# A change to a kernel

A Trainium2 kernel in raw Bass. Each change is traced through the code before it is run; then its result is given, and at the end why.

## The inputs

The reference program's inputs, by name, type and shape:

~~~text
x: float32 [32, 256, 256]
condB_t: float32 [32]
itok_B_34_63: int32 [32]
fside_Bx16xSxS_0: float32 [32, 16, 256, 256]
condB_dt: float32 [32]
condB_gatescore: float32 [32]
mask_Bx1xSxS_bk0: bool [32, 1, 256, 256]
L0_cond_W1: float32 [128, 512]
L0_cond_b1: float32 [512]
L0_cond_W2: float32 [512, 512]
L0_cond_b2: float32 [512]
L0_cond_Wsc: float32 [512, 256]
L0_cond_bsc: float32 [256]
L0_cond_Wsh: float32 [512, 256]
L0_cond_bsh: float32 [256]
L0_cond_gamma: float32 [256, 256]
L0_cond_beta: float32 [256, 256]
L0_cond_W_in: float32 [256, 256]
L0_cond_b_in: float32 [256]
L0_cond_W_out: float32 [256, 256]
L0_cond_b_out: float32 [256]
L1_cond_W_ada: float32 [256, 512]
L1_cond_b_ada: float32 [512]
L1_cond_Wq: float32 [256, 256]
L1_cond_bq: float32 [256]
L1_cond_Wk: float32 [256, 256]
L1_cond_bk: float32 [256]
L1_cond_Wv: float32 [256, 256]
L1_cond_bv: float32 [256]
L1_cond_Wo: float32 [256, 256]
L1_cond_bo: float32 [256]
L1_cond_W1: float32 [256, 1024]
L1_cond_b1: float32 [1024]
L1_cond_W2: float32 [1024, 256]
L1_cond_b2: float32 [256]
L1_cond_g2: float32 [256]
L1_cond_beta2: float32 [256]
L2_cond_A_grid: float32 [2, 256, 256]
L2_cond_B_grid: float32 [3, 256, 256]
L3_cond_Wq: float32 [256, 256]
L3_cond_bq: float32 [256]
L3_cond_Wk: float32 [256, 256]
L3_cond_bk: float32 [256]
L3_cond_Wv: float32 [256, 256]
L3_cond_bv: float32 [256]
L3_cond_Wo: float32 [256, 256]
L3_cond_bo: float32 [256]
L3_cond_W1: float32 [256, 1024]
L3_cond_b1: float32 [1024]
L3_cond_W2: float32 [1024, 256]
L3_cond_b2: float32 [256]
L3_cond_gamma1: float32 [256]
L3_cond_beta1: float32 [256]
L3_cond_gamma2: float32 [256]
L3_cond_beta2: float32 [256]
~~~

## The kernel

This version passes the check below. Parts that the changes do not touch are left out, as marked.

~~~python
import math
from contextlib import ExitStack
import numpy as np
import concourse.bass as bass
from concourse import mybir
F32 = mybir.dt.float32
F32R = mybir.dt.float32r
BF16 = mybir.dt.bfloat16
FP16 = mybir.dt.float16
U8 = mybir.dt.uint8
I32 = mybir.dt.int32
ALU = mybir.AluOpType
ACT = mybir.ActivationFunctionType
AX = mybir.AxisListType
NEG = -1.0e30
EPS = 1e-5
COLS = {}
_n = 0
for _name, _k in (("b_in", 2), ("bq1", 2), ("bk1", 2), ("bf1", 8), ("bq3", 2), ("bk3", 2), ("bf3", 8),
                  ("g2", 2), ("beta2", 2), ("ga1", 2), ("be1", 2), ("ga2", 2), ("be2", 2),
                  ("c1", 4), ("c2", 4), ("csc", 2), ("csh", 2), ("ada", 4),
                  ("fr0", 1), ("ph0", 1), ("pi0", 1), ("fr1", 1)):
    COLS[_name] = (_n, _n + _k)
    _n += _k
NCOL = _n
ROWS = {n: i for i, n in enumerate(("b_out", "bv1", "bo1", "b21", "bv3", "bo3", "b23"))}
SQUARE = {n: 8192 + 512 * i for i, n in enumerate(("W_in", "W_out", "o1", "o3", "q1", "k1", "v1", "q3", "k3", "v3"))}
class Engine:
    def __init__(self, eng, new_sem, name, cost, signal):
        self.eng, self.new_sem, self.name, self.cost, self.signal = eng, new_sem, name, cost, signal
        self.table = None
        self.seen = {}
        self.sem, self.count, self.n_sems = None, 0, 0
        self.at = 0.0
    def wait(self, tokens):
        for sem, value, _ in tokens:
            if self.seen.get(sem.name, 0) < value:
                self.seen[sem.name] = value
                self.eng.wait_ge(sem, value)
    def when(self, tokens, cost):
        self.at = max([self.at, *(x[2] for x in tokens)]) + cost
        return self.at
    def __call__(self, tokens, fn, cost=None, table=None):
        self.wait(tokens)
        cost = self.cost if cost is None else cost
        if table not in (None, self.table):
            self.table, cost = table, cost + 1.28
        if self.sem is None or self.count >= 4000:
            self.sem, self.count = self.new_sem(f"s_{self.name}{self.n_sems}"), 0
            self.n_sems += 1
        self.count += 1
        fn(self.eng).then_inc(self.sem, 1)
        return (self.sem, self.count, self.when(tokens, cost) + self.signal)
    def go(self, tokens, fn, cost=None, table=None):
        yield max([0.0, *(x[2] for x in tokens)]), self
        return self(tokens, fn, cost, table)
    def send(self, tokens, slot, out, in_, more=False):
        yield max([0.0, *(x[2] for x in tokens)]), self
        return self.dma(tokens, slot, out, in_, more)
    def dma(self, tokens, slot, out, in_, more=False):
        self.wait(tokens if more else [*tokens, (slot[0], slot[1], 0.0)])
        slot[1] += 16
        self.eng.dma_start(out, in_).then_inc(slot[0], 16)
        return (slot[0], slot[1], self.when(tokens, self.cost) + 2.0)
class Buf:
    def __init__(self, t):
        self.t, self.free = t, []
class Ring:
    def __init__(self, tensors):
        self.bufs = [Buf(t) for t in tensors]
    def get(self):
        while not self.bufs:
            yield None
        return self.bufs.pop(0)
    def get_all(self, n):
        while len(self.bufs) < n:
            yield None
        return [self.bufs.pop(0) for _ in range(n)]
    def put(self, buf, tokens):
        buf.free = list(tokens)
        self.bufs.append(buf)
class Shared(Ring):
    def __init__(self, tensors, most):
        super().__init__(tensors)
        self.most, self.oldest, self.held, self.owner = most, 0, {}, {}
    def get(self, b):
        while not self.bufs or b != self.oldest and len(self.bufs) - 1 < self.most - self.held.get(self.oldest, 0):
            yield None
        buf = self.bufs.pop(0)
        self.held[b] = self.held.get(b, 0) + 1
        assert self.held[b] <= self.most
        self.owner[id(buf)] = b
        return buf
    def put(self, buf, tokens):
        self.held[self.owner[id(buf)]] -= 1
        super().put(buf, tokens)
def build(nc, A, OUT, scr, NB=32, NS=4):
    ctx = ExitStack()
    with ctx:
        def sb(name, shape, dt=F32):
            return ctx.enter_context(nc.sbuf_tensor(name, shape, dt))
        def sem(name):
            return ctx.enter_context(nc.semaphore(name))
        def slot(name):
            return [sem(name), 0]
        PE, DV, AC, PL, SP = (Engine(e, sem, n, c, s) for e, n, c, s in (
# ... lines 107 to 117 left out
        caus = sb("caus", [128, 256])
# ... lines 119 to 121 left out
        MU = sb("MU", [128, 512], U8)
        MN = sb("MN", [128, 512], BF16)
        identb = sb("identb", [128, 128], BF16)
        BT = [sb(f"BT{i}", [128, 1024]) for i in range(3)]
        Qs = [sb(f"Qs{i}", [128, 512], F32R) for i in range(3)]
        Ks = [sb(f"Ks{i}", [128, 1024], F32R) for i in range(3)]
        U = Shared([sb(f"U{i}", [128, 512]) for i in range(24)], 8)
        R = Ring([sb(f"R{i}", [128, 512], F32R) for i in range(8)])
        SM = Ring([sb(f"SM{i}", [128, 16]) for i in range(8)])
        PB = Ring([sb(f"PB{i}", [128, 512]) for i in range(4)])
        PH = Ring([sb(f"PH{i}", [128, 512], FP16) for i in range(4)])
        PO = Ring([sb(f"PO{i}", [128, 512], FP16) for i in range(4)])
        VP = Ring([sb(f"VP{i}", [128, 2 * 16 * 52], BF16) for i in range(2)])
        mx = [sb(f"mx{i}", [128, 64]) for i in range(2)]
        RD = Ring([sb(f"RD{i}", [128, 128]) for i in range(2)])
        bank = [ctx.enter_context(nc.psum_tensor(f"bank{i}", [128, 512], F32)) for i in range(8)]
        LB, SB_, TB, VB = Ring(bank[0:3]), Ring(bank[3:5]), Ring(bank[5:7]), Ring(bank[7:8])
# ... lines 139 to 147 left out
        def col(name, i=0):
            a = COLS[name][0] + i
            return cols[:, a:a + 1]
        def row(name):
            return rows[:, ROWS[name] * 256:ROWS[name] * 256 + 256]
        def row2(name):
            return row(name).unsqueeze(1).broadcast_to([128, 2, 256])
        def v2(t):
            return t[:, :].rearrange("p (a n) -> p a n", a=2)
        def f32(t):
            return t[:, :].bitcast(F32)
        def wide(v):
            return v.unsqueeze(1).broadcast_to([128, 2, 256])
        t_id0 = PL([], lambda e: e.memset(ident[:, :], 0.0))
        t_c0 = PL([], lambda e: e.memset(caus[:, :], 0.0))
        t_id = PL([t_id0], lambda e: e.affine_select(out=ident[:, :], in_=ident[:, :], compare_op=ALU.not_equal,
                                                     fill=1.0, base=0, pattern=[[-1, 128]], channel_multiplier=1))
        t_caus = PL([t_c0], lambda e: e.affine_select(out=caus[:, 128:256], in_=caus[:, 128:256],
                                                      compare_op=ALU.is_ge, fill=NEG, base=0,
                                                      pattern=[[-1, 128]], channel_multiplier=1))
# ... lines 168 to 181 left out
        def run(g):
            try:
                while True:
                    next(g)
            except StopIteration as e:
                return e.value
# ... lines 188 to 204 left out
        def half_silu(z, t_z, out):
            h = run(U.get(0))
            n = z.shape[-1]
            t = AC([t_z] + h.free, lambda e: e.activation(h.t[:, 0:n], z, ACT.Tanh))
            t = DV([t], lambda e: e.scalar_tensor_tensor(out=out, in0=h.t[:, 0:n], scalar=1.0, in1=z,
                                                         op0=ALU.add, op1=ALU.mult))
            U.put(h, [t])
            return t
# ... lines 213 to 236 left out
        def small_lin(waits, n_out, n_k, weight, rhs, evac):
            b = run(LB.get())
            for m in range(n_out):
                def mm(e, m=m):
                    for k in range(n_k):
                        last = e.matmul(b.t[:, m * 32:m * 32 + 32], weight(k, m), rhs(k),
                                        start=(k == 0), stop=(k == n_k - 1))
                    return last
                t = PE(waits + b.free, mm)
            t = evac(b.t, t)
            LB.put(b, [t])
            return t
        def evac_half(name, n, dst, plus):
            def go(ps, t):
                for m in range(n):
                    t2 = DV([t, t_cols], lambda e, m=m: e.tensor_scalar(dst[:, m, :], ps[:, m * 32:m * 32 + 32],
                                                                        col(name, m), plus, ALU.add, ALU.mult))
                return t2
            return go
# ... lines 256 to 273 left out
        b_ = run(LB.get())
        def mm(e):
            for k in range(2):
                last = e.matmul(b_.t[0:32, :], hc[:, 8 + k, :], CWA[:, k * 512:k * 512 + 512],
                                start=(k == 0), stop=(k == 1))
            return last
        t_cond = PE([t, t_cw] + b_.free, mm)
        t = DV([t_cond, t_ab0], lambda e: e.tensor_tensor(adar[:, :], b_.t[0:32, :], adab[:, :], ALU.add))
        LB.put(b_, [t])
        t = DV([t], lambda e: e.tensor_scalar(adar[:, 0:256], adar[:, 0:256], 1.0, None, ALU.add))
        t_scr = SP.dma([t], d_scr, scr[:, :], adar[:, :])
        for x in PB.bufs:
            x.free = [t_scr]
        t_x = {}
        def load_x():
            for b in range(NB):
                while b > state["started"] + 1:
                    yield None
                xt = yield from U.get(b)
                xn = yield from U.get(b)
                ab = yield from U.get(b)
                s = d_x[b % 2]
                yield from SP.send(xt.free + xn.free, s, xt.t[:, :], A["xT"][b])
                t = yield from SP.send([], s, xn.t[:, :], A["x"][b], True)
                t2 = yield from SP.send([t_scr] + ab.free, d_ab[b % 2], ab.t[:, :], scr[b, :].unsqueeze(0).broadcast_to([128, 512]))
                t_x[b] = (xt, xn, ab, t, t2)
        SP.dma([], d_cst[3], gT[:, :], A["gT"])
        t_gb = SP.dma([], d_cst[3], bT[:, :], A["bT"], True)
        t_rows = SP.dma([], d_cst[4], rows[:, :], A["rows"].unsqueeze(0).broadcast_to([128, len(ROWS) * 256]))
        s = [run(U.get(0)) for _ in range(2)]
        for i in range(2):
# ... lines 305 to 320 left out
        t = SP.dma(w, d_cst[5], ce[:, 0:48], A["edge"], True)
        t_cf = DV([t], lambda e: e.tensor_tensor(cP[:, :], b1[:, :], a1[:, :], ALU.subtract))
        t_cf = DV([t_cf], lambda e: e.tensor_scalar(cP[:, :], cP[:, :], 0.5, None, ALU.mult))
        t_cf = DV([t], lambda e: e.tensor_tensor(cM[:, :], b1[:, :], a1[:, :], ALU.add))
# ... lines 325 to 327 left out
        def edges(t, base):
            v = t[:, :].rearrange("p (a n) -> p a n", a=2)
            return [v[:, :, 252 * i:252 * i + 4] for i in range(2)]
        def e4(t, i):
            return t.rearrange("p (a i j) -> p a i j", a=2, i=2)[:, :, i, :]
# ... lines 333 to 340 left out
        def several(b, n):
            got = []
            for _ in range(n):
                got.append((yield from U.get(b)))
            return got
        def lin_T(name, X, waits):
            b = yield from LB.get()
            a = SQUARE[name]
            def mm(e):
                for m in range(2):
                    for k in range(2):
                        w = Wf[:, a + k * 256 + m * 128:a + k * 256 + m * 128 + 128]
                        last = e.matmul(b.t[:, m * 256:m * 256 + 256], w, X.t[:, k * 256:k * 256 + 256],
                                        start=(k == 0), stop=(k == 1))
                return last
            return b, (yield from PE.go(waits + [t_wf] + b.free, mm, 1.9))
        def lin_N(name, X, waits):
            b = yield from LB.get()
            a = SQUARE[name]
            def mm(e):
                for m in range(2):
                    for k in range(2):
                        x = X.t[:, k * 256 + m * 128:k * 256 + m * 128 + 128]
                        last = e.matmul(b.t[:, m * 256:m * 256 + 256], x, Wf[:, a + k * 256:a + k * 256 + 256],
                                        start=(k == 0), stop=(k == 1))
                return last
            return b, (yield from PE.go(waits + [t_wf] + b.free, mm, 1.9))
        def split(src, t_src, H, L):
            th = yield from AC.go([t_src] + H.free, lambda e: e.activation(H.t[:, :], src, ACT.Copy))
            tl = yield from PL.go([t_src, th] + L.free,
                                  lambda e: e.tensor_tensor(L.t[:, :], src, f32(H.t), ALU.subtract))
            return tl
        def turn(x, t_x):
            b = yield from LB.get()
            def mm(e):
                for d in range(2):
                    for s in range(2):
                        last = e.transpose(b.t[:, d * 256 + s * 128:d * 256 + s * 128 + 128],
                                           x[:, s * 256 + d * 128:s * 256 + d * 128 + 128], ident[:, :])
                return last
            return b, (yield from PE.go([t_x, t_id] + b.free, mm, 0.45))
        def rstd(v, out, t_v):
            t = yield from PL.go([t_v], lambda e: e.tensor_scalar(out, v, EPS, 1.0, ALU.add, ALU.mult), 0.15)
            return (yield from PL.go([t, t_mh], lambda e: e.tensor_tensor(out, out, mh[:, 0:out.shape[-1]], ALU.pow), 0.57))
        def norm_tokens(x, t_x, out, w_out):
            m = yield from SM.get()
            st, mv, rs = m.t[:, 0:12], m.t[:, 12:16], None
            for s in range(2):
                t = yield from DV.go([t_x] + m.free, lambda e, s=s: e.bn_stats(st[:, s * 6:s * 6 + 6], x[:, s * 256:s * 256 + 256]), 0.35)
            for s in range(2):
                t2 = yield from DV.go([t], lambda e, s=s: e.bn_aggr(mv[:, s * 2:s * 2 + 2], st[:, s * 6:s * 6 + 6]), 0.1)
            t = yield from rstd(mv[:, 1:4:2], st[:, 0:2], t2)
            for s in range(2):
                t3 = yield from DV.go([t] + w_out, lambda e, s=s: e.tensor_scalar(
                    out[:, s * 256:s * 256 + 256], x[:, s * 256:s * 256 + 256], mv[:, 2 * s:2 * s + 1],
                    st[:, s:s + 1], ALU.subtract, ALU.mult), 0.2)
            SM.put(m, [t3])
            return t3
        def norm_all(x, t_x, b, release):
            u = yield from U.get(b)
            h = yield from U.get(b)
            m = yield from SM.get()
            st, mv, g, v, rs = m.t[:, 0:6], m.t[:, 6:8], m.t[:, 8:10], m.t[:, 10:11], m.t[:, 11:12]
            t = yield from DV.go([t_x] + m.free, lambda e: e.bn_stats(st, x[:, :]))
            t = yield from DV.go([t], lambda e: e.bn_aggr(mv, st), 0.1)
            t = yield from DV.go([t], lambda e: e.scalar_tensor_tensor(out=mv[:, 1:2], in0=mv[:, 0:1], scalar=mv[:, 0:1],
                                                         in1=mv[:, 1:2], op0=ALU.mult, op1=ALU.add), 0.1)
            k = yield from LB.get()
            t = yield from PE.go([t, t_ones] + k.free, lambda e: e.matmul(k.t[:, 0:2], ones[:, :], mv, start=True, stop=True), 0.45)
            t = yield from DV.go([t], lambda e: e.tensor_copy(g, k.t[:, 0:2]), 0.15)
            LB.put(k, [t])
            t = yield from DV.go([t], lambda e: e.scalar_tensor_tensor(out=v, in0=g[:, 0:1], scalar=g[:, 0:1], in1=g[:, 1:2],
                                                         op0=ALU.mult, op1=ALU.subtract), 0.1)
            t = yield from DV.go([t], lambda e: e.tensor_scalar(v, v, -1.0, None, ALU.mult), 0.1)
            t_rs = yield from rstd(v, rs, t)
            t = yield from DV.go([t, t_gb] + u.free, lambda e: e.scalar_tensor_tensor(
                out=u.t[:, :], in0=x[:, :], scalar=g[:, 0:1], in1=gT[:, :], op0=ALU.subtract, op1=ALU.mult))
            release(t)
            t = yield from DV.go([t, t_rs], lambda e: e.scalar_tensor_tensor(
                out=u.t[:, :], in0=u.t[:, :], scalar=rs, in1=bT[:, :], op0=ALU.mult, op1=ALU.add))
            SM.put(m, [t])
            for d in range(2):
                t2 = yield from DV.go([t, t_hs, t_hb], lambda e, d=d: e.tensor_scalar(
                    u.t[:, d * 256:d * 256 + 256], u.t[:, d * 256:d * 256 + 256], hs[:, d, b:b + 1],
                    hb[:, d, b:b + 1], ALU.mult, ALU.add), 0.2)
            t = yield from AC.go([t2] + h.free, lambda e: e.activation(h.t[:, :], u.t[:, :], ACT.Tanh), None, "exp")
            t = yield from DV.go([t], lambda e: e.scalar_tensor_tensor(out=u.t[:, :], in0=h.t[:, :], scalar=1.0, in1=u.t[:, :],
                                                         op0=ALU.add, op1=ALU.mult))
            U.put(h, [t])
            return u, t
        live, done = [], set()
        def add(rank, generator):
            live.append([rank, None, generator])
        n_st = len(Qs)
        state = {"n": 0, "stage": [0, 0, 0, 0], "bt": {}, "mx": [[], []], "mn": [], "mu": [], "stacked": 0,
                 "st": [list(t_kz) for _ in Qs], "btfree": [[], [], []], "turn": 0, "started": -1}
        def load_biases():
            for n in range(8 * NB):
                b, j, i = n // 8, n % 8, n % 3
                while state["btfree"][i] is None:
                    yield None
                t = yield from SP.send(state["btfree"][i], d_bt[i], BT[i][:, :], A["bias"][b, j])
                state["btfree"][i] = None
                if j == 0:
                    while state["mn"] is None:
                        yield None
                    tm = yield from SP.send(state["mu"], d_m, MU[:, :], A["mask"][b])
                    state["mu"] = [(yield from PL.go([tm] + state["mn"], lambda e: e.tensor_scalar(MN[:, :], MU[:, :], NEG, 0.0,
                                                                                   ALU.mult, ALU.add), 0.8))]
                    state["mn"] = None
                state["bt"][n] = t
        def heads(x, b, ctx_, V, Qt, Kt, waits):
            causal = x == 3
            if not causal:
                state["turn"] = b + 1
            number = state["n"]
            state["n"] += 1
            mxt, mx_i = mx[number % 2], number % 2
            t_q, t_k, t_v = waits
            stacks = {}
            pairs = [(j, et) for j in range(4) for et in range(2)]
            def stack():
                for j in range(4):
                    i = state["stacked"] % n_st
                    while state["st"][i] is None:
                        yield None
                    state["stacked"] += 1
                    w, state["st"][i] = [t_q, t_k] + state["st"][i], None
                    r = slice(32 * j, 32 * j + 32)
                    q3 = lambda t: t.rearrange("p (a n) -> p a n", a=2)
                    for c, src in enumerate((Qt[0], Qt[1], Qt[0])):
                        t = yield from SP.send(w, d_st[i], f32(Qs[i])[32 * c:32 * c + 32, :], f32(src.t)[r, :], c > 0)
                    for c, src in enumerate((Kt[0], Kt[0], Kt[1])):
                        for h in range(2):
                            p, s = 32 * c + 16 * h, 32 * j + 16 * h
                            t = yield from SP.send(w, d_st[i], q3(f32(Ks[i]))[p:p + 16, :, 256 * h:256 * h + 256],
                                       q3(f32(src.t))[s:s + 16, :, :], True)
                    stacks[j] = (t, i)
                for r in (*Qt, *Kt):
                    R.put(r, [x[0] for x in stacks.values()])
            scores, turned, last_exp = {}, {}, []
            pv = {}
            def stage1(n):
                j, et = pairs[n]
                t_st, i = stacks[j]
                k2 = Ks[i][0:96, et * 512:et * 512 + 512]
                P = []
                if not causal:
                    nb = 8 * b + 2 * j + et
                    while nb not in state["bt"]:
                        yield None
                    bt, t_b = BT[nb % 3], state["bt"].pop(nb)
                for q in range(2):
                    sbk = yield from SB_.get()
                    pb = yield from PB.get()
                    w = 128 if causal and q == 0 else 256
                    rhs = k2.rearrange("p (h k) -> p h k", h=2)[:, :, 0:w]
                    def mm(e, q=q, sbk=sbk, rhs=rhs, w=w):
                        o = sbk.t[:, 0:2 * w].rearrange("p (h k) -> p h k", h=2)
                        last = e.matmul(o, Qs[i][0:96, et * 256 + q * 128:et * 256 + q * 128 + 128], rhs,
                                        start=True, stop=causal)
                        if not causal:
                            mask = MN[:, q * 256:q * 256 + 256].unsqueeze(1).broadcast_to([128, 2, 256])
                            last = e.matmul(o, identb[:, :], mask, start=False, stop=True)
                        return last
                    t = yield from PE.go([t_st] + ([] if causal else state["mu"]) + sbk.free, mm, 0.22 if causal else 0.44)
                    te, tms = [], []
                    for h in range(2):
                        c = 4 * n + 2 * q + h
                        if causal:
                            bias, tb = (caus[:, 128:256] if q == 0 else caus[:, :]), t_caus
                        else:
                            bias, tb = bt[:, q * 512 + h * 256:q * 512 + h * 256 + 256], t_b
                        o = pb.t[:, h * 256:h * 256 + w]
                        tm = yield from DV.go([t, tb] + pb.free + state["mx"][mx_i], lambda e, o=o, sbk=sbk, h=h, w=w, bias=bias, c=c:
                                e.tensor_tensor_reduce(o, sbk.t[:, h * w:h * w + w], bias, -1.0, 3.0e38,
                                                       ALU.add, ALU.min, mxt[:, c:c + 1]), 0.35)
                        tms.append((tm, o, c))
                    SB_.put(sbk, [tm])
                    for tm_, o, c in tms:
                        te.append((yield from AC.go([tm_], lambda e, o=o, c=c: e.activation(
                            o, o, ACT.Exp, scale=-1.0, bias=mxt[:, c:c + 1]), 0.37, "exp")))
                    P.append((pb, te))
                    last_exp.append(te[-1])
                    if q == 1:
                        if et == 1:
                            state["st"][i] = [t]
                        if not causal:
                            state["btfree"][nb % 3] = [tm]
                            if n == 7:
                                state["mn"] = [t]
                scores[n] = P
            def stage2(n):
                P = scores.pop(n)
                out = []
                for h in range(2):
                    tb = yield from TB.get()
                    ph = yield from PH.get()
                    po = yield from PO.get()
                    blocks = [(0, 0), (0, 1), (1, 1)] if causal else [(0, 0), (0, 1), (1, 0), (1, 1)]
                    def mm(e, h=h, tb=tb, blocks=blocks):
                        for c, (k, q) in enumerate(blocks):
                            last = e.transpose(tb.t[:, c * 128:c * 128 + 128],
                                               P[q][0].t[:, h * 256 + k * 128:h * 256 + k * 128 + 128], ident[:, :])
                        return last
                    t = yield from PE.go([P[0][1][h], P[1][1][h], t_id] + tb.free, mm, 0.11 * len(blocks))
                    w = 128 * len(blocks)
                    th = yield from AC.go([t] + ph.free, lambda e, tb=tb, ph=ph, w=w: e.activation(ph.t[:, 0:w], tb.t[:, 0:w],
                                                                                     ACT.Copy), 0.44 if not causal else 0.36)
                    tl = yield from DV.go([th] + po.free, lambda e, tb=tb, ph=ph, po=po, w=w: e.tensor_tensor(
                        po.t[:, 0:w], tb.t[:, 0:w], ph.t[:, 0:w], ALU.subtract), 0.6 if not causal else 0.47)
                    TB.put(tb, [tl])
                    out.append((ph, po, th, tl, blocks))
                for pb, _ in P:
                    PB.put(pb, [t])
                turned[n] = out
            def stage3(n):
                j, et = pairs[n]
                if et == 0:
                    pv["b"] = yield from VB.get()
                vb = pv["b"]
                for h, (ph, po, th, tl, blocks) in enumerate(turned.pop(n)):
                    head = 8 * et + 2 * j + h
                    def mm(e, h=h, ph=ph, po=po, blocks=blocks, head=head):
                        for q in range(2):
                            ks = [(c, k) for c, (k, qq) in enumerate(blocks) if qq == q]
                            o = (q * 4 + et * 2 + h) * 64
                            for i, (c, k) in enumerate(ks):
                                vv = V.t[:, (k * 16 + head) * 52:(k * 16 + head) * 52 + 49]
                                e.matmul(vb.t[:, o:o + 49], ph.t[:, c * 128:c * 128 + 128], vv,
                                         start=(i == 0), stop=False)
                                last = e.matmul(vb.t[:, o:o + 49], po.t[:, c * 128:c * 128 + 128], vv,
                                                start=False, stop=(i == len(ks) - 1))
                        return last
                    t = yield from PE.go([th, tl, t_v] + vb.free, mm, 0.04 * 2 * len(blocks))
                    PH.put(ph, [t])
                    PO.put(po, [t])
                if et == 1:
                    m = yield from SM.get()
                    u = yield from RD.get()
                    pvv = vb.t[:, :].rearrange("p (g c) -> p g c", c=64)
                    t1 = yield from DV.go([t] + m.free, lambda e: e.reciprocal(m.t[:, 0:8].unsqueeze(2), pvv[:, :, 48:49]), 0.12)
                    red = u.t[:, 0:128].rearrange("p (g d) -> p g d", d=16)
                    t2 = yield from DV.go([t] + u.free, lambda e: e.tensor_reduce(
                        red, pvv[:, :, 0:48].rearrange("p g (k d) -> p g d k", k=3), AX.X, ALU.add), 0.47)
                    VB.put(vb, [t1, t2])
                    o = ctx_.t[:, :].rearrange("p (a c) -> p a c", a=4)[:, :, 32 * j:32 * j + 32]\
                        .rearrange("p a (h d) -> p a h d", h=2)
                    t3 = yield from DV.go([t1, t2] + ctx_.free, lambda e: e.tensor_tensor(
                        o, u.t[:, 0:128].rearrange("p (a h d) -> p a h d", a=4, h=2),
                        m.t[:, 0:8].rearrange("p (a h) -> p a h", a=4).unsqueeze(3).broadcast_to([128, 4, 2, 16]),
                        ALU.mult), 0.2)
                    SM.put(m, [t3])
                    RD.put(u, [t3])
                    pv["t"] = t3
            def in_turn(k, stage, ready):
                while state["stage"][k] != number:
                    yield None
                for n in range(len(pairs)):
                    while not ready(n):
                        yield None
                    yield from stage(n)
                if k == 1:
                    state["mx"][mx_i] = last_exp[-1:]
                state["stage"][k] += 1
            def stack_in_turn():
                while state["stage"][0] != number:
                    yield None
                yield from stack()
                state["stage"][0] += 1
            add(0, stack_in_turn())
            add(1, in_turn(1, stage1, lambda n: pairs[n][0] in stacks))
            add(1, in_turn(2, stage2, lambda n: n in scores))
            add(1, in_turn(3, stage3, lambda n: n in turned))
            while state["stage"][3] <= number:
                yield None
            VP.put(V, [pv["t"]])
            return ctx_, pv["t"]
        def qkv(x, b, h, t_h):
            while x == 1 and state["turn"] != b:
                yield None
            ctx_ = yield from U.get(b)
            us = yield from several(b, 2)
            V = yield from VP.get()
            rs = yield from R.get_all(4)
            res, toks = [], []
            for i, (name, sc) in enumerate((("q", 0.25), ("k", 1.0))):
                u, hi, lo = us[i], rs[2 * i], rs[2 * i + 1]
                k, t = yield from lin_T(f"{name}{x}", h, [t_h])
                for m in range(2):
                    t2 = yield from DV.go([t, t_cols] + u.free, lambda e, m=m: e.tensor_scalar(
                        u.t[:, m * 256:m * 256 + 256], k.t[:, m * 256:m * 256 + 256], col(f"b{name}{x}", m), sc,
                        ALU.add, ALU.mult), 0.35)
                LB.put(k, [t2])
                t3 = yield from split(u.t[:, :], t2, hi, lo)
                res.append((hi, lo))
                toks.append(t3)
            U.put(us[1], [toks[1]])
            k, t = yield from lin_N(f"v{x}", h, [t_h])
# ... lines 640 to 643 left out
            for s in range(2):
                vs = V.t[:, s * 832:s * 832 + 832].rearrange("p (h c) -> p h c", c=52)
                us = u.t[:, s * 256:s * 256 + 256].rearrange("p (h d) -> p h d", d=16)
                ta = yield from AC.go([t2] + V.free, lambda e, vs=vs, us=us: e.activation(vs[:, :, 0:16], us, ACT.Copy), 0.31)
                tb = yield from PL.go([ta], lambda e, vs=vs, us=us: e.tensor_tensor(us, us, vs[:, :, 0:16], ALU.subtract), 0.63)
                tc = yield from AC.go([tb], lambda e, vs=vs, us=us: e.activation(vs[:, :, 16:32], us, ACT.Copy), 0.31)
                td = yield from PL.go([tc], lambda e, vs=vs, us=us: e.tensor_tensor(vs[:, :, 32:48], us, vs[:, :, 16:32],
                                                                      ALU.subtract), 0.63)
            U.put(u, [td])
            return ctx_, V, res[0], res[1], (toks[0], toks[1], td)
        def proj_out(b, name, c, t_c, res, t_res):
            h = yield from U.get(b)
            k, t = yield from turn(c.t, t_c)
            U.put(c, [t])
            t = yield from AC.go([t] + h.free, lambda e: e.activation(h.t[:, :], k.t[:, :], ACT.Copy))
            LB.put(k, [t])
            k, t = yield from lin_N(name, h, [t])
            U.put(h, [t])
            t = yield from DV.go([t, t_res], lambda e: e.tensor_tensor(res.t[:, :], k.t[:, :], res.t[:, :], ALU.add))
            LB.put(k, [t])
            return t
        def ffn(x, b, h, t_h, w1, w2, bias):
            act, ts = (yield from several(b, 4)), []
            us = yield from several(b, 2 if x == 1 else 0)
            for g in range(4):
                k, a = (yield from LB.get()), act[g]
                def mm(e):
                    for f in range(2):
                        for d in range(2):
                            c = w1 * 2048 + d * 1024 + (2 * g + f) * 128
                            last = e.matmul(k.t[:, f * 256:f * 256 + 256], Wf[:, c:c + 128],
                                            h.t[:, d * 256:d * 256 + 256], start=(d == 0), stop=(d == 1))
                    return last
                t = yield from PE.go([t_h, t_wf] + k.free, mm, 1.9)
                for f in range(2):
                    t2 = yield from AC.go([t, t_cols] + a.free, lambda e, f=f: e.activation(
                        a.t[:, f * 256:f * 256 + 256], k.t[:, f * 256:f * 256 + 256], ACT.Identity,
                        scale=0.5 if x == 1 else 1.0, bias=col(bias, 2 * g + f)), 0.35)
                LB.put(k, [t2])
                ts.append(t2)
            U.put(h, [t])
            for g in range(4):
                a = act[g]
                if x == 1:
                    u = us[g % 2]
                    t = yield from AC.go([ts[g]] + u.free, lambda e: e.activation(u.t[:, :], a.t[:, :], ACT.Tanh,
                                                                                  scale=1.702), None, "exp")
                    ts[g] = yield from DV.go([t], lambda e: e.scalar_tensor_tensor(
                        out=a.t[:, :], in0=u.t[:, :], scalar=1.0, in1=a.t[:, :], op0=ALU.add, op1=ALU.mult))
                    u.free = [ts[g]]
                elif g == 0:
                    ts[0] = yield from AC.go(ts, lambda e: e.activation(a.t[:, :], a.t[:, :], ACT.Gelu), None, "gelu")
                else:
                    ts[g] = AC([ts[g]], lambda e: e.activation(a.t[:, :], a.t[:, :], ACT.Gelu), None, "gelu")
            for u in us:
                U.put(u, u.free)
            acc = yield from LB.get()
            for g in range(4):
                a = act[g]
                def mm(e):
                    for f in range(2):
                        for q in range(2):
                            c = w2 * 2048 + (2 * g + f) * 256
                            last = e.matmul(acc.t[:, q * 256:q * 256 + 256],
                                            a.t[:, f * 256 + q * 128:f * 256 + q * 128 + 128], Wf[:, c:c + 256],
                                            start=(g == 0 and f == 0 and q == 0), stop=(g == 3 and f == 1),
                                            skip_group_check=True)
                    return last
                t = yield from PE.go([ts[g], t_wf] + acc.free, mm, 1.9)
                U.put(a, [t])
            return acc, t
        def scaled_turn(b, x, t_x, gn, bn):
            h = yield from U.get(b)
            k, t = yield from turn(x.t, t_x)
            U.put(x, [t])
            for d in range(2):
                t2 = yield from AC.go([t, t_cols] + h.free, lambda e, d=d: e.activation(
                    h.t[:, d * 256:d * 256 + 256], k.t[:, d * 256:d * 256 + 256], ACT.Identity,
                    scale=col(gn, d), bias=col(bn, d)), 0.36)
            LB.put(k, [t2])
            return h, t2
        def stream(b):
            state["started"] = b
            while b not in t_x:
                yield None
            xt, xn, ab, t_in, t_ab = t_x.pop(b)
            u, t = yield from norm_all(xt.t, t_in, b, lambda t: U.put(xt, [t]))
            t_xb = yield from PL.go([t_in, t_rows], lambda e: e.tensor_tensor(v2(xn.t), v2(xn.t), row2("b_out"), ALU.add))
# ... lines 732 to 734 left out
            for m in range(2):
                t2 = yield from AC.go([t, t_cols] + y.free, lambda e, m=m: e.activation(
                    y.t[:, m * 256:m * 256 + 256], k.t[:, m * 256:m * 256 + 256], ACT.Identity, bias=col("b_in", m)),
                    0.4)
            LB.put(k, [t2])
# ... lines 740 to 750 left out
            k, t2 = yield from turn(x1.t, t)
            th = yield from AC.go([t2] + h.free, lambda e: e.activation(h.t[:, :], k.t[:, :], ACT.Copy))
            LB.put(k, [th])
            t_r = yield from PL.go([t, t2, t_rows], lambda e: e.tensor_tensor(v2(x1.t), v2(x1.t), row2("bo1"), ALU.add))
            w = yield from qkv(1, b, h, th)
            c, t = yield from heads(1, b, *w)
            t3 = yield from proj_out(b, "o1", c, t, x1, t_r)
# ... lines 758 to 765 left out
            def inner(x, a, z):
                return v2(x)[:, :, a:z]
# ... lines 768 to 774 left out
            def edge(coef, out, t_out):
                ts = []
                for q in range(2):
                    ev = e4(s.t[:, 0:16], q)
                    ta = yield from DV.go([t_f, t_cf] + s.free, lambda e, q=q, ev=ev: e.tensor_tensor(ev, edges(f.t, 0)[q],
                                                                                  e4(coef[:, :], q), ALU.mult))
                    ts.append((yield from DV.go([ta, t_out], lambda e, q=q, ev=ev: e.tensor_reduce(
                        v2(out)[:, :, 255 * q:255 * q + 1], ev.unsqueeze(2), AX.X, ALU.add))))
                return ts
# ... lines 784 to 791 left out
            t_w1 = yield from DV.go([t_h] + w1.free, lambda e: e.tensor_tensor(inner(w1.t, 1, 255), inner(p.t, 2, 256),
                                                                 inner(p.t, 0, 254), ALU.subtract))
            t_we = yield from edge(eg, w1.t, t_re[1])
            SM.put(s, t_we)
            t_w1 = yield from DV.go([t_a, t_w1] + t_we, lambda e: e.tensor_tensor(w1.t[:, :], w1.t[:, :], m.t[:, :], ALU.subtract))
            U.put(m, [t_w1])
            t_w2 = yield from PL.go([t_f, t_w1], lambda e: e.tensor_tensor(p.t[:, :], f.t[:, :], cB0[:, :], ALU.mult))
            H1, L1, H2, L2 = yield from R.get_all(4)
            ta = yield from split(w1.t[:, :], t_w1, H1, L1)
            U.put(w1, [ta])
            tb = yield from split(p.t[:, :], t_w2, H2, L2)
            U.put(p, [tb])
            k = yield from LB.get()
            def mm(e):
                for q in range(2):
                    n = 0
                    for a, hl in ((0, (H1, L1)), (1, (H2, L2))):
                        for w in hl:
                            for kt in range(2):
                                last = e.matmul(k.t[:, q * 256:q * 256 + 256],
                                                Gm[:, a * 512 + kt * 256 + q * 128:a * 512 + kt * 256 + q * 128 + 128],
                                                w.t[:, kt * 256:kt * 256 + 256], start=(n == 0), stop=(n == 7))
                                n += 1
                return last
# ... lines 816 to 845 left out
        def batches(first):
            for b in range(first, NB, NS):
                yield from stream(b)
# ... lines 849 to 878 left out
        SP.wait([(x[0], x[1], 0.0) for x in (*d_out, d_scr)])
def _tiles(a, p=128):
    k = a.shape[0] // p
    return np.ascontiguousarray(a.reshape(k, p, a.shape[1]).transpose(1, 0, 2)).reshape(p, -1)
def _cols(v):
    return v.reshape(-1, 128).T
def _layout(i):
# ... lines 886 to 900 left out
    G = np.zeros((256, 256), f)
# ... lines 902 to 910 left out
    B = i["x"].shape[0]
    grid = lambda a: np.ascontiguousarray(a.reshape(-1, 2, 128, 256).transpose(0, 2, 1, 3)).reshape(-1, 128, 512)
    flip = lambda a: np.ascontiguousarray(a.transpose(1, 0).reshape(2, 128, 256).transpose(1, 0, 2)).reshape(128, 512)
# ... lines 914 to 937 left out
def kernel(**inputs):
# ... lines 939 to 941 left out
    B = arrays["in_x"].shape[0]
    nc = bacc.Bacc("TRN2", target_bir_lowering=False, num_devices=1)
    A = {n[3:]: nc.dram_tensor(n, a.shape, mybir.dt.from_np(a.dtype), kind="ExternalInput").ap()
         for n, a in arrays.items()}
    out = nc.dram_tensor("out_0", (B, 128, 512), F32, kind="ExternalOutput").ap()
    scr = nc.dram_tensor("ada_rows", (32, 512), F32, kind="Internal").ap()
# ... lines 948 to 952 left out
~~~

## The check

Each version is built for the chip and then run in the instruction-level simulator with its race detector on. The run must end, and the outputs must be finite and agree with the reference within bounds. A version can fail by a data race, a semaphore race, a deadlock, NaN or inf, wrong values, a read of memory that it has not written, or a refusal by the build. The simulator fills memory that was never written with NaN and refuses most reads of bytes that still belong to an earlier tile. The race detector takes semaphore waits and drains, with what follows from them, as order. Queue order serves between TensorE's matmuls and transposes, except in the row-tile case below; on another engine it does not order a compute instruction's write after an earlier compute instruction's read, whatever the distance. It also counts as data races, when nothing orders them, two engines on one PSUM bank and 32-partition quadrant, reads included; two matmuls from different row tiles of one tiling mode into one bank and quadrant; and two Pool instructions in which different Q7 cores both read or both write the same 16 partitions, the cores being counted from each operand's start partition. A wait on an engine's compute instruction covers its earlier compute instructions. Most reads of SBUF or PSUM bytes last written under another tensor's name are refused, padding included.

## Change 1, to the kernel above

~~~diff
--- before.py
+++ after.py
@@ -432,7 +432,7 @@
         def add(rank, generator):
             live.append([rank, None, generator])
         n_st = len(Qs)
-        state = {"n": 0, "stage": [0, 0, 0, 0], "bt": {}, "mx": [[], []], "mn": [], "mu": [], "stacked": 0,
+        state = {"n": 0, "stage": [0] * 8, "bt": {}, "mx": [[], []], "mn": [], "mu": [], "stacked": 0,
                  "st": [list(t_kz) for _ in Qs], "btfree": [[], [], []], "turn": 0, "started": -1}
         def load_biases():
             for n in range(8 * NB):
@@ -478,90 +478,114 @@
                     stacks[j] = (t, i)
                 for r in (*Qt, *Kt):
                     R.put(r, [x[0] for x in stacks.values()])
-            scores, turned, last_exp = {}, {}, []
             pv = {}
-            def stage1(n):
+            banks, sums, probs, turned, highs, pieces = [], [], {}, [], [], {}
+            blocks = [(0, 0), (0, 1), (1, 1)] if causal else [(0, 0), (0, 1), (1, 0), (1, 1)]
+            w_all = 128 * len(blocks)
+            def until(ready):
+                while not ready():
+                    yield None
+            def score(n):
                 j, et = pairs[n]
+                yield from until(lambda: j in stacks)
                 t_st, i = stacks[j]
-                k2 = Ks[i][0:96, et * 512:et * 512 + 512]
-                P = []
-                if not causal:
-                    nb = 8 * b + 2 * j + et
-                    while nb not in state["bt"]:
-                        yield None
-                    bt, t_b = BT[nb % 3], state["bt"].pop(nb)
+                k2 = Ks[i][0:96, et * 512:et * 512 + 512].rearrange("p (h k) -> p h k", h=2)
                 for q in range(2):
                     sbk = yield from SB_.get()
-                    pb = yield from PB.get()
                     w = 128 if causal and q == 0 else 256
-                    rhs = k2.rearrange("p (h k) -> p h k", h=2)[:, :, 0:w]
-                    def mm(e, q=q, sbk=sbk, rhs=rhs, w=w):
+                    def mm(e):
                         o = sbk.t[:, 0:2 * w].rearrange("p (h k) -> p h k", h=2)
-                        last = e.matmul(o, Qs[i][0:96, et * 256 + q * 128:et * 256 + q * 128 + 128], rhs,
+                        last = e.matmul(o, Qs[i][0:96, et * 256 + q * 128:et * 256 + q * 128 + 128], k2[:, :, 0:w],
                                         start=True, stop=causal)
                         if not causal:
                             mask = MN[:, q * 256:q * 256 + 256].unsqueeze(1).broadcast_to([128, 2, 256])
                             last = e.matmul(o, identb[:, :], mask, start=False, stop=True)
                         return last
-                    t = yield from PE.go([t_st] + ([] if causal else state["mu"]) + sbk.free, mm, 0.22 if causal else 0.44)
-                    te, tms = [], []
+                    t = yield from PE.go([t_st] + ([] if causal else state["mu"]) + sbk.free, mm,
+                                         0.24 if causal else 0.45)
+                    banks.append((sbk, t, w))
+                if et == 1:
+                    state["st"][i] = [t]
+                if not causal and n == 7:
+                    state["mn"] = [t]
+            def bias(n):
+                if not causal:
+                    nb = 8 * b + n
+                    yield from until(lambda: nb in state["bt"])
+                    bt, t_b = BT[nb % 3], state["bt"].pop(nb)
+                for q in range(2):
+                    yield from until(lambda: banks)
+                    pb = yield from PB.get()
+                    sbk, t, w = banks.pop(0)
+                    tms = []
                     for h in range(2):
                         c = 4 * n + 2 * q + h
                         if causal:
-                            bias, tb = (caus[:, 128:256] if q == 0 else caus[:, :]), t_caus
+                            add_, tb = (caus[:, 128:256] if q == 0 else caus[:, :]), t_caus
                         else:
-                            bias, tb = bt[:, q * 512 + h * 256:q * 512 + h * 256 + 256], t_b
+                            add_, tb = bt[:, q * 512 + h * 256:q * 512 + h * 256 + 256], t_b
                         o = pb.t[:, h * 256:h * 256 + w]
-                        tm = yield from DV.go([t, tb] + pb.free + state["mx"][mx_i], lambda e, o=o, sbk=sbk, h=h, w=w, bias=bias, c=c:
-                                e.tensor_tensor_reduce(o, sbk.t[:, h * w:h * w + w], bias, -1.0, 3.0e38,
-                                                       ALU.add, ALU.min, mxt[:, c:c + 1]), 0.35)
-                        tms.append((tm, o, c))
-                    SB_.put(sbk, [tm])
-                    for tm_, o, c in tms:
-                        te.append((yield from AC.go([tm_], lambda e, o=o, c=c: e.activation(
-                            o, o, ACT.Exp, scale=-1.0, bias=mxt[:, c:c + 1]), 0.37, "exp")))
-                    P.append((pb, te))
-                    last_exp.append(te[-1])
-                    if q == 1:
-                        if et == 1:
-                            state["st"][i] = [t]
-                        if not causal:
-                            state["btfree"][nb % 3] = [tm]
-                            if n == 7:
-                                state["mn"] = [t]
-                scores[n] = P
-            def stage2(n):
-                P = scores.pop(n)
-                out = []
+                        tms.append((yield from DV.go(
+                            [t, tb] + pb.free + state["mx"][mx_i],
+                            lambda e: e.tensor_tensor_reduce(o, sbk.t[:, h * w:h * w + w], add_, -1.0, 3.0e38,
+                                                             ALU.add, ALU.min, mxt[:, c:c + 1]),
+                            0.35 if w == 256 else 0.22)))
+                    SB_.put(sbk, tms[1:])
+                    sums.append((pb, tms, w))
+                if not causal:
+                    state["btfree"][nb % 3] = tms[1:]
+            def exponent(n):
+                for q in range(2):
+                    yield from until(lambda: sums)
+                    pb, tms, w = sums.pop(0)
+                    te = []
+                    for h in range(2):
+                        c, o = 4 * n + 2 * q + h, pb.t[:, h * 256:h * 256 + w]
+                        te.append((yield from AC.go([tms[h]], lambda e: e.activation(
+                            o, o, ACT.Exp, scale=-1.0, bias=mxt[:, c:c + 1]), 0.37 if w == 256 else 0.26, "exp")))
+                    probs.setdefault(n, []).append((pb, te))
+                if n == 7:
+                    state["mx"][mx_i] = te[1:]
+            def flip(n):
+                yield from until(lambda: len(probs.get(n, ())) == 2)
+                P = probs.pop(n)
                 for h in range(2):
                     tb = yield from TB.get()
-                    ph = yield from PH.get()
-                    po = yield from PO.get()
-                    blocks = [(0, 0), (0, 1), (1, 1)] if causal else [(0, 0), (0, 1), (1, 0), (1, 1)]
-                    def mm(e, h=h, tb=tb, blocks=blocks):
+                    def mm(e):
                         for c, (k, q) in enumerate(blocks):
                             last = e.transpose(tb.t[:, c * 128:c * 128 + 128],
                                                P[q][0].t[:, h * 256 + k * 128:h * 256 + k * 128 + 128], ident[:, :])
                         return last
-                    t = yield from PE.go([P[0][1][h], P[1][1][h], t_id] + tb.free, mm, 0.11 * len(blocks))
-                    w = 128 * len(blocks)
-                    th = yield from AC.go([t] + ph.free, lambda e, tb=tb, ph=ph, w=w: e.activation(ph.t[:, 0:w], tb.t[:, 0:w],
-                                                                                     ACT.Copy), 0.44 if not causal else 0.36)
-                    tl = yield from DV.go([th] + po.free, lambda e, tb=tb, ph=ph, po=po, w=w: e.tensor_tensor(
-                        po.t[:, 0:w], tb.t[:, 0:w], ph.t[:, 0:w], ALU.subtract), 0.6 if not causal else 0.47)
-                    TB.put(tb, [tl])
-                    out.append((ph, po, th, tl, blocks))
+                    t = yield from PE.go([P[0][1][h], P[1][1][h], t_id] + tb.free, mm, 0.115 * len(blocks))
+                    turned.append((tb, t))
                 for pb, _ in P:
                     PB.put(pb, [t])
-                turned[n] = out
-            def stage3(n):
+            def high(n):
+                for h in range(2):
+                    yield from until(lambda: turned)
+                    ph = yield from PH.get()
+                    tb, t = turned.pop(0)
+                    th = yield from AC.go([t] + ph.free, lambda e: e.activation(ph.t[:, 0:w_all], tb.t[:, 0:w_all],
+                                                                                ACT.Copy), 0.36 if causal else 0.46)
+                    highs.append((tb, ph, th))
+            def low(n):
+                for h in range(2):
+                    yield from until(lambda: highs)
+                    po = yield from PO.get()
+                    tb, ph, th = highs.pop(0)
+                    tl = yield from DV.go([th] + po.free, lambda e: e.tensor_tensor(
+                        po.t[:, 0:w_all], tb.t[:, 0:w_all], ph.t[:, 0:w_all], ALU.subtract), 0.47 if causal else 0.6)
+                    TB.put(tb, [tl])
+                    pieces.setdefault(n, []).append((ph, po, th, tl))
+            def product(n):
                 j, et = pairs[n]
+                yield from until(lambda: len(pieces.get(n, ())) == 2)
                 if et == 0:
                     pv["b"] = yield from VB.get()
                 vb = pv["b"]
-                for h, (ph, po, th, tl, blocks) in enumerate(turned.pop(n)):
+                for h, (ph, po, th, tl) in enumerate(pieces.pop(n)):
                     head = 8 * et + 2 * j + h
-                    def mm(e, h=h, ph=ph, po=po, blocks=blocks, head=head):
+                    def mm(e):
                         for q in range(2):
                             ks = [(c, k) for c, (k, qq) in enumerate(blocks) if qq == q]
                             o = (q * 4 + et * 2 + h) * 64
@@ -593,26 +617,20 @@
                     SM.put(m, [t3])
                     RD.put(u, [t3])
                     pv["t"] = t3
-            def in_turn(k, stage, ready):
+            stages = (score, bias, exponent, flip, high, low, product)
+            def in_turn(k):
                 while state["stage"][k] != number:
                     yield None
-                for n in range(len(pairs)):
-                    while not ready(n):
-                        yield None
-                    yield from stage(n)
-                if k == 1:
-                    state["mx"][mx_i] = last_exp[-1:]
+                if k == 0:
+                    yield from stack()
+                else:
+                    assert state["stage"][3] >= number - 1
+                    for n in range(len(pairs)):
+                        yield from stages[k - 1](n)
                 state["stage"][k] += 1
-            def stack_in_turn():
-                while state["stage"][0] != number:
-                    yield None
-                yield from stack()
-                state["stage"][0] += 1
-            add(0, stack_in_turn())
-            add(1, in_turn(1, stage1, lambda n: pairs[n][0] in stacks))
-            add(1, in_turn(2, stage2, lambda n: n in scores))
-            add(1, in_turn(3, stage3, lambda n: n in turned))
-            while state["stage"][3] <= number:
+            for k in range(8):
+                add(0 if k == 0 else 1, in_turn(k))
+            while state["stage"][7] <= number:
                 yield None
             VP.put(V, [pv["t"]])
             return ctx_, pv["t"]
~~~

### Trace

1. The diff in order.
 - `state["stage"]` grows from 4 counters to 8.
 - `stage1` becomes `score` (PE into banks 3-4, reads `Qs`, `Ks`, `MN`), `bias` (DV into `PB` and `mx`, reads `BT`, `caus`) and `exponent` (AC in place on `PB`).
 - `stage2` becomes `flip` (PE into banks 5-6), `high` (AC into `PH`) and `low` (DV into `PO`).
 - `stage3` becomes `product` (PE into bank 7).
 - Lists `banks`, `sums`, `turned`, `highs` and dicts `probs`, `pieces` carry tokens between stages.
 - `in_turn` takes only `k`, has an assert, and the end wait reads `state["stage"][7]`.

2. Late binding. `mm` and the lambdas no longer bind `q`, `sbk`, `w`, `h`, `tb` as defaults. `go` yields, then calls `fn` inside the same `yield from`, so the enclosing generator is suspended in that iteration and the names keep their values. In `bias(n)` the nested function name is not reused as an operand: `add_` is. Closed.

3. Score banks. At n=0, q=0 takes bank3 and q=1 takes bank4. The next get waits for `SB_.put(sbk, tms[1:])`. `tms[1:]` is the h=1 DV token, and a wait on it covers the h=0 instruction on that engine. PE then waits through `sbk.free`. The causal q=0 width is 128, carried as `w` in `banks`, so `sbk.t[:, h*w:h*w+w]` matches the written 2*w columns. Closed.

4. `PB` and exp. `bias` waits `pb.free`, set by `flip` to the last transpose of both heads. `exponent` waits `tms[h]`, and `flip` waits `P[0][1][h]` and `P[1][1][h]`. Each pb goes back only after h=1, so all its reads are covered. Columns o and c are recomputed identically: n=7, q=1, h=1 gives c=31, within 64.

5. `mx` reuse. Number N+2 uses the same `mx` as N, and needs `state["mx"][mx_i]` from exponent n=7 of N. Can `bias` of N+2 start earlier? `bias` of N+1 must have finished 16 `PB` gets with 4 buffers, hence at least 12 puts by `flip` of N+1. That flip started only after flip of N ended, which needed exponent 7 of N. After the last `probs` append, `state["mx"]` and the stage counter change with no yield between. For `score` of N+2, 16 bank gets of N+1 imply 14 released by bias, hence at least 10 `PB` puts. The assert `stage[3] >= number - 1` therefore holds; for number 0 it is 0 >= -1. Closed.

6. `TB`, `PH`, `PO`. PE fills bank5/6, AC reads into ph, DV waits `[th]` and subtracts, and `TB.put(tb, [tl])` orders the next PE write after both readers, as tl waits th. ScalarE and VectorE are serialized on the bank. `PH`/`PO` go back with the PE token of `product`. The fp16 outputs are in SBUF, and only one PSUM input enters the DV subtract. Legal.

7. Can the stages starve each other in the builder? Each small ring here has one consumer stage in turn order. `flip` needs two `PB` of four; `low` frees `TB`; `product` needs two `PH`/`PO` of four and the sole VB. No cycle appears. Emitted waits name only instructions already emitted, so they cannot cross. In `product` the unchanged tail returns bank 7, `SM` and `RD` as before.

8. Waits lost with the removed block. Old `stage1` ran `while nb not in state["bt"]: yield None` before its PE matmuls. The wait now stands only in `bias`. What else did it guard? In `load_biases`, at j=0, the `MU` load, the PL write of `MN`, the new `state["mu"]` and `state["mn"] = None` all precede `state["bt"][n] = t`. So "8b in bt" meant that the mask of batch b had been emitted. `score` has only `state["mu"]`, evaluated when the matmul is reached.

9. First batch: the loader needs no compute result, so `MN` for b=0 is emitted at the start, long before projections and stacking. No harm there.

10. Transition b=0 to b=1. Starting heads(1, 0) sets `turn` to 1, so qkv(1, 1) can run while number 0 works; there are 8 `R` for two sets of 4, and two `VP`. Stack j=0 of number 1 takes slot 4%3 = 1, freed by score n=3 of number 0. Number 1's `stacks[0]` can thus exist before score 7 of number 0 ends. Score 7 then sets `state["mn"] = [t]`, and stage[1] becomes 1.

11. Must the loader emit mask 1 before score 0 of number 1? The next score gets a bank once bias(7), q=0 of number 0 has run; that depends on `bt[7]`, not on `bt[8]`. The loader, after sending `BT` for n=8, is released by the same score 7, then has to go through `SP.send` and `PL.go`. The PL candidate carries the DMA token, 2.0 above the send. The PE candidate carries a DV token with cost 0.35 per instruction, two per bank. The estimates favour PE first. No line makes `score` wait for the loader.

12. Consequence. With PE first, `state["mu"]` still holds mask 0's PL token, already satisfied. The matmul `identb` x `MN` for batch 1 reads `MN`. PL later writes `MN` waiting for `[tm] + state["mn"]`, and that list holds number 0's score 7 token, which does not cover number 1's matmul. A PE read and a PL write of the same `MN` bytes are unordered. The values would also be the wrong mask if the read wins. Even if PL happens to be emitted between q=0 and q=1, the q=0 read stays unordered.

13. Bias buffers stay sound: `BT[nb % 3]` is read only after the `bt` wait, and `btfree` holds the last DV token. `state["st"][i]` after et=1 covers both matmuls. The scheduler lines (849-878) and the end of `stream` are left out, so the exact emission order is not provable; 31 mask transitions each offer the chance.

14. Weighing: ring and closure handling close. The one open place is `MN`: the gate through `bt` is gone from `score`. The race detector should meet the unordered read and write first; wrong values are the second form. A pass would need the unseen scheduler always to place the mask first or causal heads to fill the gap each time. The forecast is a data race.

Verdict before the run: it fails with a data race (chance of passing: 19 in 100).

### Result

The version failed with a data race.

~~~text
RaceCondition: Single-core race (core 0)
WRITE(MN) without proper synchronization with prior op READ(MN) which is PE instruction #268, but this WRITE is only synchronized with PE instructions through #258.
Prior Instruction I-1278 :  PE Matmult out=[dt.float32@bank3_set:[[512, 128], [1, 512]]] in=[dt.bfloat16@MN_set:[[512, 128], [0, 2], [1, 256]], dt.bfloat16@identb_set:[[128, 128], [1, 128]]] start_tensor_calc=False stop_tensor_calc=True tile_size=(128, 128) tile_position=(0, 0)  update:S[s_pe0]++1
Current Instruction I-1283 :  PL TensorScalarPtr wait:S[s_pe0]>=74 out=[dt.bfloat16@MN_set:[[512, 128], [1, 512]]] in=[dt.uint8@MU_set:[[512, 128], [1, 512]], -1000000000000000000000000000000, 0] op0=AluOpType.mult reverse0=False op1=AluOpType.add reverse1=False apply_transpose=False is_tensor_scalar_addr=False is_scalar_tensor_tensor=False is_tensor_tensor_scan=False negate_second_output=False  update:S[s_pool0]++1
~~~

## Trying a fix

Steps 8 and 12 found this fault: `score` lost the `bt` gate. READ(MN), PE #268, is the `identb` matmul into bank3, likely batch 1's. The PL write waits `s_pe0>=74`, the `state["mn"]` token, covering only #258. A mask counter must gate `score`; `bias` may pop `bt` first.

~~~diff
--- before.py
+++ after.py
@@ -434,5 +434,5 @@
         n_st = len(Qs)
         state = {"n": 0, "stage": [0] * 8, "bt": {}, "mx": [[], []], "mn": [], "mu": [], "stacked": 0,
-                 "st": [list(t_kz) for _ in Qs], "btfree": [[], [], []], "turn": 0, "started": -1}
+                 "st": [list(t_kz) for _ in Qs], "btfree": [[], [], []], "turn": 0, "started": -1, "masked": -1}
         def load_biases():
             for n in range(8 * NB):
@@ -449,4 +449,5 @@
                                                                                    ALU.mult, ALU.add), 0.8))]
                     state["mn"] = None
+                    state["masked"] = b
                 state["bt"][n] = t
         def heads(x, b, ctx_, V, Qt, Kt, waits):
@@ -489,4 +490,6 @@
                 j, et = pairs[n]
                 yield from until(lambda: j in stacks)
+                if not causal:
+                    yield from until(lambda: state["masked"] >= b)
                 t_st, i = stacks[j]
                 k2 = Ks[i][0:96, et * 512:et * 512 + 512].rearrange("p (h k) -> p h k", h=2)
~~~

`score` now reads `state["mu"]` only after the write of its own mask is emitted. The loader cannot emit the next mask until score 7 of that batch sets `state["mn"]`, and that PE token covers every mask read. The loader needs only earlier scores and biases, so no cycle appears. The remaining risk is a second fault in the split stages or the left-out scheduler; rings and closures traced sound, so a pass is likely. Chance of passing: 87 in 100.

The patched version passed the check.

The race is gone and the check passes; the patched version was not run on a chip. The patch cures the fault: `score` picks up its own mask's token, so real waits order PE and PL both ways. It gives up only scoring ahead of the mask's emission, and keeps the split stages. The cause's "must gate" is too strong for a counter: any marker that tells batch b's mask from the one before, is set after the new `state["mu"]` and is not popped before `score` has read it would do. That the read is batch 1's stays a guess at left-out scheduler lines.

## Why change 1 failed

The deciding rule, from the message, is that a write must be synchronized with the prior read. In the passing kernel `while nb not in state["bt"]` before the matmul protected the single buffer `MN`. A chip is harmed too: the Trainium skill's architecture overview has engines running in parallel, ordered only by semaphores, and with no wait between them the early matmul can read a stale mask or a half-written one.

The trace in hindsight. The forecast of a data race was right. Step 8 decided it, by listing what the removed `bt` wait had guarded; steps 10 to 12 followed it to the unordered pair. The recounts in steps 5 and 10 hold. The result settles the doubt of steps 11 and 13: PE was emitted first, I-1278 before I-1283. Step 11's "The estimates favour PE first" and step 9's "emitted at the start" rested on left-out scheduler lines. Step 12's wrong mask values are not shown by the failing run, which reports only the race. The patched version passed, which agrees with step 14's finding that `MN` was the one open place.

To carry over. When a stage is split and a host-side wait moves to one half, list everything the loader emits before it satisfies that wait, and check that the other half still cannot pick up an old token for a tile that is written again, such as `MN`.
